# A change to a kernel

A Trainium2 kernel in raw Bass. Each change is traced through the code before it is run; then its result is given, and at the end why.

## The inputs

From the reference program:

~~~python
kernel_name = 'mk_dlrm_tower_d1_rec_r8_78c79f'
~~~

The reference program's inputs, by name, type and shape:

~~~text
dense_ctx: float32 [2048, 16]
ids: int32 [2048, 32]
tbl_0: float32 [1250, 64]
tbl_1: float32 [1250, 64]
tbl_2: float32 [125000, 64]
tbl_3: float32 [1250, 64]
tbl_4: float32 [1250, 64]
tbl_5: float32 [1250, 64]
tbl_6: float32 [1000, 64]
tbl_7: float32 [12500, 64]
tbl_8: float32 [1000, 64]
tbl_9: float32 [1000, 64]
tbl_10: float32 [1250, 64]
tbl_11: float32 [125000, 64]
tbl_12: float32 [125000, 64]
tbl_13: float32 [12500, 64]
tbl_14: float32 [12500, 64]
tbl_15: float32 [12500, 64]
tbl_16: float32 [12500, 64]
tbl_17: float32 [1000, 64]
tbl_18: float32 [1000, 64]
tbl_19: float32 [1250, 64]
tbl_20: float32 [1000, 64]
tbl_21: float32 [1250, 64]
tbl_22: float32 [1250, 64]
tbl_23: float32 [12500, 64]
tbl_24: float32 [1000, 64]
tbl_25: float32 [12500, 64]
tbl_26: float32 [1000, 64]
tbl_27: float32 [12500, 64]
tbl_28: float32 [1000, 64]
tbl_29: float32 [1000, 64]
tbl_30: float32 [1000, 64]
tbl_31: float32 [1000, 64]
W_top1: float32 [512, 512]
b_top1: float32 [512]
W_top2: float32 [512, 256]
b_top2: float32 [256]
W_top3: float32 [256, 1]
~~~

## The kernel

This version passes the check below.

~~~python
from contextlib import ExitStack
import numpy as np
import concourse.bass as bass
from concourse import mybir
F32 = mybir.dt.float32
BF16 = mybir.dt.bfloat16
I32 = mybir.dt.int32
U32 = mybir.dt.uint32
ALU = mybir.AluOpType
ACT = mybir.ActivationFunctionType
AX = mybir.AxisListType
P = 128
BATCH = 2048
D = 64
TILES = BATCH // P
GROUPS = 4
GT = TILES // GROUPS
GB = GT * P
ROWS = [1250, 1250, 125000, 1250, 1250, 1250, 1000, 12500, 1000, 1000, 1250, 125000, 125000, 12500, 12500,
        12500, 12500, 1000, 1000, 1250, 1000, 1250, 1250, 12500, 1000, 12500, 1000, 12500, 1000, 1000, 1000, 1000]
FIELDS = len(ROWS)
NMID = 5
NFIRST = 2
HOT_RING = 10
ADDED = (0, 1)
NSLOT = 5
SLOTS_OF = ((0,), (1,), (2, 3), (4, 2), (3, 0))
SMALL = sorted((f for f in range(FIELDS) if ROWS[f] < 2000), key=lambda f: -ROWS[f])
MIDDLE = [f for f in range(FIELDS) if 2000 <= ROWS[f] < 20000]
LARGE = [f for f in range(FIELDS) if ROWS[f] >= 20000]
GATHERED = LARGE + MIDDLE[NMID:]
NSMALL, NBIG = len(SMALL), len(GATHERED)
NSTREAM = NSMALL + NMID
ORDER = SMALL + GATHERED[:NFIRST] + MIDDLE[:NMID] + GATHERED[NFIRST:]
BIG0 = NSMALL
MID0 = NSMALL + NFIRST
LAST0 = MID0 + NMID
assert (NSMALL, NBIG, MID0, LAST0, FIELDS) == (21, 6, 23, 28, 32)
HALF = P // 2
QA, QB = 20, 16
PACKS_A = -(-sum(ROWS[f] > HALF * QB for f in SMALL) // 2)
PACKS_B = -(-(NSMALL - 2 * PACKS_A) // 2)
PACKS = PACKS_A + PACKS_B
NA, NB = 2 * PACKS_A, NSMALL - 2 * PACKS_A
SROWS = PACKS_A * QA + PACKS_B * QB
CA_COLS = NA * QA
SCOLS = CA_COLS + NB * QB
SCOLS_PAD = 2 * SROWS
CHUNKS = 4
CROWS = SROWS // CHUNKS
QM = -(-12500 // P)
DH = D // 2
SLOT = QM * DH
assert SROWS == 2 * QM and CROWS * D == SLOT and SLOT <= 2 * 2048
assert HOT_RING == 2 * NMID
assert QA * HALF >= 1250 and QB * HALF >= 1000
Q = [QA] * NA + [QB] * NB + [QM] * NMID
FROWS = 3 * NSTREAM + 2
FPAD = 96
ONE = 3 * NSTREAM
assert FROWS <= FPAD
FEAT_BATCHES = [(0, GT), (GT, TILES - GT)]
FEAT_BANKS = [(0, 0, GT), (1, 0, GT), (0, GT, 6), (0, GT + 6, 6), (1, GT, 6), (1, GT + 6, 6)]
FEAT_NEEDS = [1, 2, 3, 3, 4, 4]
FEAT_BESIDE = {9: (2, 3), 12: (4, 5)}
DENSE = 16
H1, H2 = 512, 256
K1 = FIELDS * (FIELDS - 1) // 2 + DENSE
EARLY = K1 // 2
KE = EARLY // P
MT1, MT2 = H1 // P, H2 // P
MAGIC = 1.5 * 2.0 ** 23
def early_columns():
    c = [(i, 10 + j) for i in range(10) for j in range(10)]
    for a in (0, 10):
        c += [(a + i, a + 5 + j) for i in range(5) for j in range(5)]
    for d in range(1, 5):
        c += [(5 * b + i, 5 * b + i + d) for b in range(4) for i in range(5 - d)]
    c += [(i, 20) for i in range(20)]
    c += [(i, 21) for i in range(21)]
    return c + [(i, 22) for i in range(9)]
def late_columns():
    c = [(i, 22) for i in range(9, 22)]
    c += [(i, MID0 + m) for m in range(5) for i in range(MID0)]
    c += [(MID0 + i, MID0 + i + d) for d in range(1, 5) for i in range(5 - d)]
    return c + [(i, j) for j in range(28, FIELDS) for i in range(j)]
C_RECT, C_SQ, C_DIAG, C_20, C_21, C_22 = 16, 116, 166, 206, 226, 247
L_MID, L_DIAG, L_ROWS = 13, 128, 138
assert len(early_columns()) + DENSE == EARLY and len(late_columns()) == K1 - EARLY
assert len(set(early_columns() + late_columns())) == K1 - DENSE
def pack_span(k):
    if k < PACKS_A:
        return 2 * QA * k, 2 * QA * (k + 1)
    a = CA_COLS + 2 * QB * (k - PACKS_A)
    return a, min(a + 2 * QB, SCOLS)
NI = PACKS + GT
SMALL_HOTS = GROUPS * NI
SMALL_PICKS = TILES
AHEAD = 36
PICK_RING = 4
FIRST_PICK = 10
MID_PICKS = GROUPS * NMID
SUMMED_AFTER = (3, 4, 2, 6, 8)
SPLIT_AFTER = (2, 3, 1, 4, 5)
PIECES = sum(len(x) for x in SLOTS_OF)
def hots_beside(g, m):
    n = HOT_RING
    u = g * MT1 + m
    return [j for j in range(n) if 1 + j * (MT1 * GROUPS - 4) // n == u]
def first_picks(g, m):
    j = g * MT1 + m - FIRST_PICK
    return [j] if 0 <= j < NMID else []
def late_hot(g, m):
    j = HOT_RING + g * NMID + m
    return [j] if g < GROUPS - 2 else []
def h1_columns(m):
    return [slice(0, GB)] if m < MT1 - 1 else [slice(0, GB // 2), slice(GB // 2, GB)]
TAKES_BESIDE = ((0, 1), (2,), (3,), (4,))
def h1_pieces(g, m, half):
    return (MT1 + 1) * g + m + 1 + (half if m == MT1 - 1 else 0)
def l1_done(u):
    return MT1 * (u + 1) if u < GROUPS else MT1 * GROUPS + (MT1 + MT2) * (u - GROUPS) + MT1
def dlrm_tower(nc, dense, ids, qconst, hotc, maskc, small, mids, big, w1, b1, w2, b2, w3, out):
    ctx = ExitStack()
    with ctx:
        def sb(name, shape, dt):
            return ctx.enter_context(nc.sbuf_tensor(name, shape, dt))
        def ps(name, shape, dt=F32):
            return ctx.enter_context(nc.psum_tensor(name, shape, dt))
        def sem(name):
            return ctx.enter_context(nc.semaphore(name))
        slots = sb("slots", [P, NSLOT, SLOT], F32)
        lot = sb("lot", [P, CHUNKS * SLOT], F32)
        small_sb = lot[:, :].rearrange("p (r d) -> p r d", d=D)
        h1part = lot[:, 0:MT1 * BATCH].rearrange("p (u m b) -> p u m b", u=GROUPS, m=MT1)
        h1T = lot[:, MT1 * BATCH:MT1 * BATCH + 2 * MT1 * GB].rearrange("p (u m b) -> p u m b", u=2, m=MT1)
        n_ft = TILES * FPAD // 2
        featA, featB = (slots[:, NSLOT - 1, i * n_ft:(i + 1) * n_ft].bitcast(BF16).rearrange(
            "p (t f) -> p t f", t=TILES) for i in (0, 1))
        n_id = TILES * NSTREAM
        tmp = [slots[:, NSLOT - 1, 2 * n_ft + i * n_id:2 * n_ft + (i + 1) * n_id].rearrange(
            "p (t f) -> p t f", t=TILES) for i in range(3)]
        assert 2 * n_ft + 3 * n_id <= SLOT
        tail = slots[:, :, :].rearrange("p s c -> p (s c)")[:, 0:6 * H2]
        h2 = tail[:, 0:4 * H2].rearrange("p (r t j) -> p r t j", r=2, t=2)
        b2_sb, w3_sb = tail[:, 4 * H2:5 * H2], tail[:, 5 * H2:6 * H2]
        ids_sb = sb("ids_sb", [P, TILES, FIELDS], I32)
        q_sb = sb("q_sb", [P, 2 * NSTREAM + QM], F32)
        lom = sb("lom", [P, TILES, NMID], F32)
        iota = q_sb[:, 2 * NSTREAM:2 * NSTREAM + QM]
        featAT = sb("featAT", [FPAD, BATCH], BF16)
        w2_sb = sb("w2_sb", [P, H1 // P, H2], F32)
        feat_rows = sb("feat_rows", [P, BATCH // 2], F32)
        featBT = feat_rows[0:FPAD, :].bitcast(BF16)
        hotc_sb = sb("hotc_sb", [FPAD, (PACKS + NMID) * P], BF16)
        maskc_sb = sb("maskc_sb", [FPAD, SCOLS], BF16)
        ident = sb("ident", [P, P], F32)
        identb = sb("identb", [P, P], BF16)
        sums = sb("sums", [P, SROWS], F32)
        both = sb("both", [P, 2 * SCOLS_PAD], F32)
        wide, wrest = both[:, 0:SCOLS_PAD], both[:, SCOLS_PAD:2 * SCOLS_PAD]
        wlast = sb("wlast", [P, SCOLS_PAD], BF16)
        msums = sb("msums", [P, NMID, QM], F32)
        mrest = both[:, 0:NMID * QM].rearrange("p (k q) -> p k q", k=NMID)
        assert NMID * QM <= 2 * SCOLS_PAD
        mlast = sb("mlast", [P, NMID, QM], BF16)
        def upper(x):
            return x.bitcast(BF16).rearrange("p (c h) -> p c h", h=2)[:, :, 1]
        parts = [upper(wide[:, :]), upper(wrest[:, :]), wlast[:, :]]
        mparts = [[upper(msums[:, r, :]), upper(mrest[:, r, :]), mlast[:, r, :]] for r in range(NMID)]
        n_hot = PACKS * GB // 2
        area = sb("area", [P, 2 * n_hot], F32)
        hot_at = (0, n_hot, CHUNKS * SLOT - 2 * n_hot, CHUNKS * SLOT - n_hot)
        assert hot_at[2] >= (GROUPS - 1) * MT1 * GB
        hots = [(area, area, lot, lot)[g][:, hot_at[g]:hot_at[g] + n_hot].bitcast(BF16).rearrange(
            "p (k b) -> p k b", k=PACKS) for g in range(GROUPS)]
        zE = area[:, 0:TILES * EARLY].rearrange("p (t k) -> p t k", t=TILES)
        zL = area[:, TILES * EARLY:TILES * EARLY + GT * EARLY].rearrange("p (t k) -> p t k", t=GT)
        rows = sb("rows", [P, NFIRST, TILES, D], F32)
        hotm = sb("hotm", [P, HOT_RING, GB], BF16)
        mask_z = sb("mask_z", [P, 2 * KE * GB], F32)
        masks = mask_z[:, 0:GT * SCOLS].bitcast(BF16).rearrange("p (r t c) -> p r t c", r=2, t=GT)
        prods = sb("prods", [P, GT * SCOLS], F32)
        prod = prods[:, :].rearrange("p (t c) -> p t c", t=GT)
        n_last = (NBIG - NFIRST) * GT * D
        rows_a, rows_b = feat_rows[:, 0:n_last], prods[:, 0:n_last]
        assert n_last <= min(BATCH // 2, GT * SCOLS)
        n_h2 = 6 * H2
        rows_last = [x.rearrange("p (f t d) -> p f t d", f=NBIG - NFIRST, t=GT) for x in [rows_a, rows_b] + [
            slots[:, :, :].rearrange("p s c -> p (s c)")[:, n_h2 + g * n_last:n_h2 + (g + 1) * n_last]
            for g in range(GROUPS - 2)]]
        assert n_h2 + (GROUPS - 2) * n_last <= NSLOT * SLOT
        unread = sb("unread", [P, 2, GT, QM], BF16)
        s = sb("s", [P, TILES, FIELDS], F32)
        dense_sb = sb("dense_sb", [P, TILES, DENSE], F32)
        zT = mask_z[:, :].rearrange("p (u c b) -> p u c b", u=2, c=KE)
        w1_sb = sb("w1_sb", [P, K1 // P, H1], F32)
        b1_sb = sb("b1_sb", [P, MT1], F32)
        y_sb = sb("y_sb", [P, TILES], F32)
        psD = ps("psD", [P, 3, 512])
        psL = ps("psL", [P, 2, 512])
        psZ = ps("psZ", [P, 1, 512])
        psH = ps("psH", [P, 2, 512])
        def pick_bank(n):
            return (psL[:, 0, :], psL[:, 1, :], psH[:, 0, :], psH[:, 1, :])[n % PICK_RING]
        d_ids = sem("d_ids")
        d_q = sem("d_q")
        d_const = sem("d_const")
        d_dense = sem("d_dense")
        d_small = [sem(f"d_small{c}") for c in range(CHUNKS)]
        d_mid = [[sem(f"d_mid{k}_{i}") for i in range(len(SLOTS_OF[k]))] for k in range(NMID)]
        d_added = {k: sem(f"d_added{k}") for k in ADDED}
        d_w1 = sem("d_w1")
        d_w2 = sem("d_w2")
        d_vec = sem("d_vec")
        d_big = [[sem(f"d_big{f}_{g}") for g in range(GROUPS)] for f in range(NBIG)]
        d_out = sem("d_out")
        ident_zero = sem("ident_zero")
        ident_ready = sem("ident_ready")
        chain = sem("chain")
        feat_ready = sem("feat_ready")
        featT_done = sem("featT_done")
        featT_copied = sem("featT_copied")
        dist_done = sem("dist_done")
        hot_done = sem("hot_done")
        small_summed = sem("small_summed")
        mid_summed = sem("mid_summed")
        parts_ready = sem("parts_ready")
        mparts_ready = sem("mparts_ready")
        picked = sem("picked")
        taken = sem("taken")
        zE_ready = sem("zE_ready")
        zL_body = sem("zL_body")
        zL_ready = sem("zL_ready")
        zT_done = sem("zT_done")
        zT_copied = sem("zT_copied")
        h_done = sem("h_done")
        part_copied = sem("part_copied")
        h1_added = sem("h1_added")
        h1_ready = sem("h1_ready")
        h2_ready = sem("h2_ready")
        y_made = sem("y_made")
        d_last = sem("d_last")
        block = ctx.enter_context(nc.Block())
        @block.sync
        def _(sp):
            sp.dma_start(ids_sb[:, :, :], ids).then_inc(d_ids, 16)
            sp.dma_start(q_sb[:, :], qconst).then_inc(d_q, 16)
            for c in range(CHUNKS):
                sp.dma_start(lot[:, c * SLOT:(c + 1) * SLOT],
                             small[:, c * SLOT:(c + 1) * SLOT]).then_inc(d_small[c], 16)
            for k in ADDED:
                sp.dma_start(slots[:, SLOTS_OF[k][0], :], mids[k][:, 0, :]).then_inc(d_mid[k][0], 16)
            sp.dma_start(dense_sb[:, :, :], dense).then_inc(d_dense, 16)
            sp.dma_start(b1_sb[:, :], b1).then_inc(d_vec, 16)
            def mid_half(k, i):
                sp.dma_start(slots[:, SLOTS_OF[k][i], :], mids[k][:, i, :]).then_inc(d_mid[k][i], 16)
            places = [(k, i) for k in range(NMID) for i in range(len(SLOTS_OF[k]))]
            for n, (k, i) in enumerate(places):
                if n == NSLOT - 1:
                    sp.wait_ge(featT_done, len(FEAT_BANKS))
                if n >= NSLOT:
                    sp.wait_ge(mid_summed, n - NSLOT + 1)
                if k not in ADDED:
                    mid_half(k, i)
                if n == 3:
                    sp.dma_start(w1_sb[:, :, :], w1).then_inc(d_w1, 16)
                    sp.dma_start(w2_sb[:, :, :], w2).then_inc(d_w2, 16)
            sp.wait_ge(mid_summed, PIECES)
            sp.dma_start(b2_sb, b2).then_inc(d_last, 16)
            sp.dma_start(w3_sb, w3).then_inc(d_last, 16)
            sp.wait_ge(y_made, TILES)
            sp.dma_start(out, y_sb[:, :]).then_inc(d_out, 16)
            sp.wait_ge(d_out, 16)
        @block.gpsimd
        def _(pool):
            pool.memset(ident[:, :], 0.0).then_inc(ident_zero, 1)
            pool.memset(identb[:, :], 0.0).then_inc(ident_zero, 1)
            pool.wait_ge(ident_zero, 2)
            for m in (identb, ident):
                pool.affine_select(out=m[:, :], in_=m[:, :], compare_op=ALU.not_equal, fill=1.0, base=0,
                                   pattern=[[-1, P]], channel_multiplier=1).then_inc(ident_ready, 1)
            pool.wait_ge(d_ids, 16)
            def gather(f, t):
                pool.indirect_dma_start(
                    out=rows[:, f, t, :] if f < NFIRST else rows_last[t // GT][:, f - NFIRST, t % GT, :], out_offset=None, in_=big[f],
                    in_offset=bass.IndirectOffsetOnAxis(
                        ap=ids_sb[:, t, NSTREAM + f:NSTREAM + f + 1].bitcast(U32), axis=0),
                ).then_inc(d_big[f][t // GT], 16)
            def add_half_rows(k):
                pool.wait_ge(d_mid[k][0], 16)
                pool.dma_start(slots[:, SLOTS_OF[k][0], :], mids[k][:, 1, :], accum_op=ALU.add,
                               max_dma_last_dim=2 * SLOT).then_inc(d_added[k], 16)
            def four(f, g):
                for t in range(g * GT, (g + 1) * GT):
                    gather(f, t)
            four(0, 0)
            pool.wait_ge(featT_done, len(FEAT_BANKS))
            four(1, 0)
            pool.wait_ge(dist_done, 24)
            four(0, 1)
            pool.wait_ge(dist_done, 33)
            four(1, 1)
            for k in ADDED:
                add_half_rows(k)
            for n, (g, f) in enumerate(((2, 0), (2, 1), (3, 0), (3, 1))):
                pool.wait_ge(picked, 3 + GT * n)
                four(f, g)
            pool.wait_ge(picked, SMALL_PICKS)
            step = 0
            for g in range(GROUPS):
                if g == 1:
                    pool.wait_ge(zE_ready, 2)
                if g == 2:
                    pool.wait_ge(mid_summed, PIECES)
                    step = l1_done(GROUPS - 1) + 1
                for f in range(NFIRST, NBIG):
                    if step:
                        pool.wait_ge(h_done, step if g >= 2 else min(step, l1_done(GROUPS - 1)))
                    four(f, g)
                    step += 2 if g == 0 else 1 + (f - NFIRST) % 2
        @block.scalar
        def _(act):
            n = 0
            act.dma_start(hotc_sb[:, :], hotc).then_inc(d_const, 16)
            act.dma_start(maskc_sb[:, :], maskc).then_inc(d_const, 16)
            def copy_feat(i):
                which, t0, nt = FEAT_BANKS[i]
                act.wait_ge(featT_done, i + 1)
                act.activation((featAT, featBT)[which][:, t0 * P:(t0 + nt) * P],
                               psH[0:FPAD, i % 2, :].bitcast(BF16)[:, 0:nt * P], ACT.Copy).then_inc(featT_copied, 1)
            def indicator(dst, cols, tiles=None):
                nonlocal n
                act.wait_ge(dist_done, n + 1)
                src = psD[:, n % 3, 0:cols]
                if tiles:
                    src = src.rearrange("p (t q) -> p t q", t=tiles)
                act.activation(dst, src, ACT.Relu, bias=1.0, scale=-1.0).then_inc(hot_done, 1)
                n += 1
            def small_hot(g, i):
                if g == 2 and i == 0:
                    act.wait_ge(small_summed, CHUNKS)
                if g >= 2 and i == PACKS:
                    act.wait_ge(taken, GT * (g - 1))
                if i < PACKS:
                    indicator(hots[g][:, i, :], GB)
                else:
                    indicator(masks[:, g % 2, i - PACKS, :], SCOLS)
            def mid_hot(j):
                if j >= HOT_RING:
                    act.wait_ge(picked, SMALL_PICKS + j - HOT_RING + 1)
                indicator(hotm[:, j % HOT_RING, :], GB)
            def copy_zT(u, c):
                if u >= 2:
                    act.wait_ge(h_done, l1_done(u - 2))
                act.wait_ge(zT_done, u * KE + c + 1)
                act.activation(zT[:, u % 2, c, :], psZ[:, 0, :], ACT.Copy).then_inc(zT_copied, 1)
            def early_part(u):
                for m in range(MT1):
                    for j in hots_beside(u, m):
                        mid_hot(j)
                    act.wait_ge(h_done, MT1 * u + m + 1)
                    act.activation(h1part[:, u, m, :], psH[:, (MT1 * u + m) % 2, :], ACT.Identity,
                                   bias=b1_sb[:, m:m + 1]).then_inc(part_copied, 1)
                    if u + 1 < GROUPS and m >= MT1 - KE:
                        copy_zT(u + 1, m - (MT1 - KE))
            for i in (0, 1):
                copy_feat(i)
            for g in range(GROUPS):
                for i in range(NI):
                    if g == 0 and i in FEAT_BESIDE:
                        for bank in FEAT_BESIDE[i]:
                            copy_feat(bank)
                    small_hot(g, i)
            act.wait_ge(d_vec, 16)
            act.wait_ge(taken, SMALL_PICKS)
            for c in range(KE):
                copy_zT(0, c)
            for g in range(GROUPS):
                early_part(g)
            for c in range(KE):
                copy_zT(GROUPS, c)
            for g in range(GROUPS):
                for m in range(MT1):
                    for i, b in enumerate(h1_columns(m)):
                        act.wait_ge(h1_added, h1_pieces(g, m, i))
                        act.activation(h1T[:, g % 2, m, b], h1T[:, g % 2, m, b], ACT.Relu).then_inc(h1_ready, 1)
                    for j in late_hot(g, m):
                        mid_hot(j)
                for j in late_hot(g, MT1):
                    mid_hot(j)
                if g + 1 < GROUPS:
                    for c in range(KE):
                        copy_zT(GROUPS + g + 1, c)
        @block.vector
        def _(dve):
            v = nc.vector
            done = [0]
            def link(ins):
                done[0] += 1
                ins.then_inc(chain, 1)
                dve.wait_ge(chain, done[0])
            for ft in (featA, featB):
                v.memset(ft[:, :, ONE:FPAD], 1.0)
            link(v.memset(wide[:, :], 0.0))
            dve.wait_ge(d_ids, 16)
            dve.wait_ge(d_q, 16)
            def features(ft, t0, nt):
                x, x1, x2 = (ft[:, t0:t0 + nt, i * NSTREAM:(i + 1) * NSTREAM] for i in range(3))
                sq = tmp[2][:, t0:t0 + nt, :]
                link(v.tensor_tensor(sq, x, x, ALU.mult))
                link(v.tensor_copy(x1, sq))
                v.tensor_tensor(x2, sq, x1, ALU.subtract).then_inc(feat_ready, 1)
            for b, (t0, nt) in enumerate(FEAT_BATCHES):
                tt = slice(t0, t0 + nt)
                q_b = q_sb[:, 0:NSTREAM].unsqueeze(1).to_broadcast([P, nt, NSTREAM])
                rq_b = q_sb[:, NSTREAM:2 * NSTREAM].unsqueeze(1).to_broadcast([P, nt, NSTREAM])
                raw, hi = ids_sb[:, tt, 0:NSTREAM], featA[:, tt, 0:NSTREAM]
                link(v.scalar_tensor_tensor(out=tmp[0][:, tt, :], in0=raw, scalar=0.5, in1=rq_b, op0=ALU.add,
                                            op1=ALU.mult))
                link(v.tensor_scalar(tmp[1][:, tt, :], tmp[0][:, tt, :], -0.5, MAGIC, ALU.add, ALU.add))
                link(v.tensor_scalar_add(hi, tmp[1][:, tt, :], -MAGIC))
                features(featA, t0, nt)
                link(v.tensor_tensor(tmp[0][:, tt, :], hi, q_b, ALU.mult))
                link(v.tensor_tensor(featB[:, tt, 0:NSTREAM], raw, tmp[0][:, tt, :], ALU.subtract))
                v.tensor_tensor(lom[:, tt, :], raw[:, :, NSMALL:NSTREAM], tmp[0][:, tt, NSMALL:NSTREAM], ALU.subtract)
                features(featB, t0, nt)
            def halves(x, half, width):
                pp = slice(half * HALF, (half + 1) * HALF)
                na = width * QA * PACKS_A
                return [x[pp, c0:c1].rearrange("p (k h q) -> p k h q", h=width, q=q)[:, :, half % width, :]
                        for c0, c1, q in ((0, na, QA), (na, width * SROWS, QB))]
            def split_small():
                for half in (0, 1):
                    for ab in (0, 1):
                        last = v.tensor_copy(halves(wide, half, 2)[ab], halves(sums, half, 1)[ab])
                link(last)
                link(v.tensor_tensor(wrest[:, :], wide[:, :], parts[0], ALU.subtract))
                v.tensor_tensor(wlast[:, :], wrest[:, :], parts[1], ALU.subtract).then_inc(parts_ready, 1)
            def small_take(g):
                dve.wait_ge(hot_done, NI * (g + 1))
                for t in range(GT):
                    n = g * GT + t
                    dve.wait_ge(picked, n + 1)
                    v.tensor_tensor(prod[:, t, :], pick_bank(n)[:, 0:SCOLS], masks[:, g % 2, t, :],
                                    ALU.mult).then_inc(taken, 1)
                dve.wait_ge(taken, GT * (g + 1))
                tt = slice(g * GT, (g + 1) * GT)
                v.reduce_sum(s[:, tt, 0:NA], prod[:, :, 0:CA_COLS].rearrange("p t (f q) -> p t f q", q=QA),
                             axis=AX.X)
                link(v.reduce_sum(s[:, tt, NA:NSMALL],
                                  prod[:, :, CA_COLS:SCOLS].rearrange("p t (f q) -> p t f q", q=QB), axis=AX.X))
            def mid_sum(k, i):
                r = slots[:, SLOTS_OF[k][i], :]
                if k in ADDED:
                    dve.wait_ge(d_added[k], 16)
                    v.reduce_sum(msums[:, k, :], r.rearrange("p (r d) -> p r d", d=DH), axis=AX.X).then_inc(mid_summed, 1)
                else:
                    dve.wait_ge(d_mid[k][i], 16)
                    v.reduce_sum(msums[:, k, i * QM // 2:(i + 1) * QM // 2], r.rearrange("p (r d) -> p r d", d=D),
                                 axis=AX.X).then_inc(mid_summed, 1)
            def mid_parts(k):
                dve.wait_ge(mid_summed, SUMMED_AFTER[k])
                link(v.tensor_tensor(mrest[:, k, :], msums[:, k, :], mparts[k][0], ALU.subtract))
                v.tensor_tensor(mlast[:, k, :], mrest[:, k, :], mparts[k][1], ALU.subtract).then_inc(mparts_ready, 1)
            def mid_take(j):
                g, k = divmod(j, NMID)
                n = SMALL_PICKS + j
                dve.wait_ge(picked, n + 1)
                dve.wait_ge(taken, n - 1)
                for t in range(GT):
                    tile = g * GT + t
                    last = v.scalar_tensor_tensor(out=unread[:, n % 2, t, :], in0=iota, scalar=lom[:, tile, k:k + 1],
                                                  in1=psL[:, n % 2, t * QM:(t + 1) * QM],
                                                  op0=ALU.is_equal, op1=ALU.mult,
                                                  accum_out=s[:, tile, MID0 + k:MID0 + k + 1])
                last.then_inc(taken, 1)
            def big_rows(f, g0, g1):
                for g in range(g0, g1):
                    dve.wait_ge(d_big[f][g], 16 * GT)
                tt = slice(g0 * GT, g1 * GT)
                link(v.reduce_sum(s[:, tt, BIG0 + f:BIG0 + f + 1], rows[:, f, tt, :], axis=AX.X))
            def outer(dst, tt, i0, ni, j0, nj):
                nt = tt.stop - tt.start
                return v.tensor_tensor(dst.rearrange("p t (i j) -> p t i j", j=nj),
                                       s[:, tt, i0:i0 + ni].unsqueeze(3).to_broadcast([P, nt, ni, nj]),
                                       s[:, tt, j0:j0 + nj].unsqueeze(2).to_broadcast([P, nt, ni, nj]), ALU.mult)
            def by_one(dst, tt, i0, ni, j):
                nt = tt.stop - tt.start
                return v.tensor_tensor(dst, s[:, tt, i0:i0 + ni],
                                       s[:, tt, j:j + 1].to_broadcast([P, nt, ni]), ALU.mult)
            def diagonal(dst, tt, i0, nb, b, d):
                x = s[:, tt, i0:i0 + nb * b].rearrange("p t (k i) -> p t k i", i=b)
                return v.tensor_tensor(dst.rearrange("p t (k i) -> p t k i", i=b - d),
                                       x[:, :, :, 0:b - d], x[:, :, :, d:b], ALU.mult)
            def early_small(tt):
                v.tensor_copy(zE[:, tt, 0:DENSE], dense_sb[:, tt, :])
                outer(zE[:, tt, C_RECT:C_SQ], tt, 0, 10, 10, 10)
                outer(zE[:, tt, C_SQ:C_SQ + 25], tt, 0, 5, 5, 5)
                outer(zE[:, tt, C_SQ + 25:C_DIAG], tt, 10, 5, 15, 5)
                c = C_DIAG
                for d in range(1, 5):
                    diagonal(zE[:, tt, c:c + 4 * (5 - d)], tt, 0, 4, 5, d)
                    c += 4 * (5 - d)
                by_one(zE[:, tt, C_20:C_21], tt, 0, 20, 20)
            def early_big(tt):
                by_one(zE[:, tt, C_21:C_22], tt, 0, 21, 21)
                by_one(zE[:, tt, C_22:EARLY], tt, 0, 9, 22).then_inc(zE_ready, 1)
            def early_group(g):
                tt = slice(g * GT, (g + 1) * GT)
                for f in range(NFIRST):
                    big_rows(f, g, g + 1)
                early_big(tt)
            def late_body(g):
                tt = slice(g * GT, (g + 1) * GT)
                by_one(zL[:, :, 0:L_MID], tt, 9, 13, 22)
                v.tensor_tensor(zL[:, :, L_MID:L_DIAG].rearrange("p t (j i) -> p t j i", i=MID0),
                                s[:, tt, MID0:MID0 + 5].unsqueeze(3).to_broadcast([P, GT, 5, MID0]),
                                s[:, tt, 0:MID0].unsqueeze(2).to_broadcast([P, GT, 5, MID0]),
                                ALU.mult).then_inc(zL_body, 1)
            def late_last(g):
                tt = slice(g * GT, (g + 1) * GT)
                for f in range(NFIRST, NBIG):
                    dve.wait_ge(d_big[f][g], 16 * GT)
                link(v.reduce_sum(s[:, tt, LAST0:FIELDS].rearrange("p t f -> p f t"), rows_last[g],
                                  axis=AX.X))
                c = L_DIAG
                for d in range(1, 5):
                    diagonal(zL[:, :, c:c + 5 - d], tt, MID0, 1, 5, d)
                    c += 5 - d
                for j in range(28, FIELDS):
                    last = by_one(zL[:, :, c:c + j], tt, 0, j, j)
                    c += j
                last.then_inc(zL_ready, 1)
            def late_z(g):
                if g:
                    dve.wait_ge(zT_done, KE * (GROUPS + g))
                dve.wait_ge(taken, SMALL_PICKS + NMID * (g + 1))
                late_body(g)
                late_last(g)
            def add_half(g, m):
                if g >= 2 and m == 0:
                    dve.wait_ge(h_done, l1_done(GROUPS + g - 2) + MT2)
                n = l1_done(GROUPS + g) - MT1 + m
                dve.wait_ge(h_done, n + 1)
                if g == 0 and m == 0:
                    dve.wait_ge(part_copied, MT1 * GROUPS)
                for b in h1_columns(m):
                    v.tensor_tensor(h1T[:, g % 2, m, b], psH[:, n % 2, b], h1part[:, g, m, b],
                                    ALU.add).then_inc(h1_added, 1)
            second = slice(TILES // 2, TILES)
            def outputs(g, m):
                n = l1_done(GROUPS + g) + m
                dve.wait_ge(h_done, n + 1)
                if g == 0 and m == 0:
                    dve.wait_ge(d_last, 32)
                u = MT2 * g + m
                if u >= 2:
                    dve.wait_ge(y_made, 2 * (u - 1))
                v.tensor_tensor(h2[:, m, :, :], psH[:, n % 2, :].rearrange("p (t j) -> p t j", t=2),
                                b2_sb.unsqueeze(1).to_broadcast([P, 2, H2]), ALU.add).then_inc(h2_ready, 1)
                dve.wait_ge(h2_ready, u + 1)
                for t in (0, 1):
                    tile = g * GT + 2 * m + t
                    v.scalar_tensor_tensor(out=h2[:, m, t, :], in0=h2[:, m, t, :], scalar=0.0, in1=w3_sb,
                                           op0=ALU.max, op1=ALU.mult,
                                           accum_out=y_sb[:, tile:tile + 1]).then_inc(y_made, 1)
            for c in range(CHUNKS):
                dve.wait_ge(d_small[c], 16)
                rr = slice(c * CROWS, (c + 1) * CROWS)
                v.reduce_sum(sums[:, rr], small_sb[:, rr, :], axis=AX.X).then_inc(small_summed, 1)
            dve.wait_ge(small_summed, CHUNKS)
            split_small()
            small_take(0)
            mid_sum(2, 0)
            small_take(1)
            mid_sum(2, 1)
            small_take(2)
            dve.wait_ge(d_dense, 16)
            early_small(slice(0, GT))
            early_group(0)
            small_take(3)
            early_small(slice(GT, 2 * GT))
            early_group(1)
            mid_parts(2)
            early_small(second)
            mid_sum(0, 0)
            mid_parts(0)
            mid_sum(1, 0)
            mid_parts(1)
            early_group(2)
            mid_sum(3, 0)
            early_group(3)
            mid_sum(3, 1)
            mid_parts(3)
            mid_take(0)
            mid_take(1)
            mid_sum(4, 0)
            mid_take(2)
            mid_take(3)
            mid_sum(4, 1)
            mid_parts(4)
            mid_take(4)
            late_z(0)
            for g in range(GROUPS):
                for m in range(MT1):
                    add_half(g, m)
                    if g + 1 < GROUPS:
                        for k in TAKES_BESIDE[m]:
                            mid_take((g + 1) * NMID + k)
                if g + 1 < GROUPS:
                    late_z(g + 1)
                outputs(g, 0)
                outputs(g, 1)
        @block.tensor
        def _(pe):
            t_ = nc.tensor
            pe.wait_ge(ident_ready, 2)
            def feat_bank(i):
                which, t0, nt = FEAT_BANKS[i]
                pe.wait_ge(feat_ready, FEAT_NEEDS[i])
                if i >= 2:
                    pe.wait_ge(featT_copied, i - 1)
                o = psH[0:FPAD, i % 2, :].bitcast(BF16)
                for t in range(nt):
                    last = t_.transpose(o[:, t * P:(t + 1) * P], (featA, featB)[which][:, t0 + t, :], identb[:, :])
                last.then_inc(featT_done, 1)
            nd = 0
            def dist_bank():
                nonlocal nd
                if nd >= 3:
                    pe.wait_ge(hot_done, nd - 2)
                nd += 1
                return psD[:, (nd - 1) % 3, :]
            def small_dist(g, i):
                o = dist_bank()
                if i < PACKS:
                    t_.matmul(o, hotc_sb[:, i * P:(i + 1) * P], featAT[:, g * GB:(g + 1) * GB],
                              start=True, stop=True).then_inc(dist_done, 1)
                else:
                    c = (g * GT + i - PACKS) * P
                    t_.matmul(o[:, 0:SCOLS], featBT[:, c:c + P], maskc_sb[:, 0:SCOLS],
                              start=True, stop=True).then_inc(dist_done, 1)
            def mid_dist(j):
                g, k = divmod(j, NMID)
                t_.matmul(dist_bank(), hotc_sb[:, (PACKS + k) * P:(PACKS + k + 1) * P],
                          featAT[:, g * GB:(g + 1) * GB], start=True, stop=True).then_inc(dist_done, 1)
            def small_pick(g, t):
                if t == 0:
                    pe.wait_ge(hot_done, NI * g + PACKS)
                n = g * GT + t
                if n >= PICK_RING:
                    pe.wait_ge(taken, n - PICK_RING + 1)
                for k in range(PACKS):
                    c0, c1 = pack_span(k)
                    for i in range(3):
                        last = t_.matmul(pick_bank(n)[:, c0:c1], hots[g][:, k, t * P:(t + 1) * P],
                                         parts[i][:, c0:c1], start=(i == 0), stop=(i == 2))
                last.then_inc(picked, 1)
            def mid_pick(j):
                g, k = divmod(j, NMID)
                pe.wait_ge(hot_done, SMALL_HOTS + j + 1)
                if g == 0:
                    pe.wait_ge(mparts_ready, SPLIT_AFTER[k])
                n = SMALL_PICKS + j
                pe.wait_ge(taken, n - 1)
                for t in range(GT):
                    for i in range(3):
                        last = t_.matmul(psL[:, n % 2, t * QM:(t + 1) * QM], hotm[:, j % HOT_RING, t * P:(t + 1) * P],
                                         mparts[k][i], start=(i == 0), stop=(i == 2))
                last.then_inc(picked, 1)
            def transposes(u, c):
                z = zE[:, u * GT:(u + 1) * GT, :] if u < GROUPS else zL
                if u < GROUPS and c == 0:
                    pe.wait_ge(zE_ready, u + 1)
                if u >= GROUPS:
                    pe.wait_ge(zL_body if c == 0 else zL_ready, u - GROUPS + 1)
                n = u * KE + c
                if n >= 1:
                    pe.wait_ge(zT_copied, n)
                for t in range(GT):
                    last = t_.transpose(psZ[:, 0, t * P:(t + 1) * P], z[:, t, c * P:(c + 1) * P], ident[:, :])
                last.then_inc(zT_done, 1)
            def h_bank_free(n):
                r = n - 2
                if r < 0:
                    pe.wait_ge(taken, SMALL_PICKS)
                    return
                if r < MT1 * GROUPS:
                    pe.wait_ge(part_copied, r + 1)
                    return
                g, i = divmod(r - MT1 * GROUPS, MT1 + MT2)
                if i < MT1:
                    pe.wait_ge(h1_added, h1_pieces(g, i, 1))
                else:
                    pe.wait_ge(h2_ready, g * MT2 + i - MT1 + 1)
            def layer1(u, m):
                n = l1_done(u) - MT1 + m
                h_bank_free(n)
                k0 = 0 if u < GROUPS else KE
                for c in range(KE):
                    pe.wait_ge(zT_copied, u * KE + c + 1)
                    last = t_.matmul(psH[:, n % 2, :], w1_sb[:, k0 + c, m * P:(m + 1) * P], zT[:, u % 2, c, :],
                                     start=(c == 0), stop=(c == KE - 1))
                last.then_inc(h_done, 1)
            def layer2(g, m, t0, t1):
                n = l1_done(GROUPS + g) + m
                if t0 == 0:
                    h_bank_free(n)
                for t in range(t0, t1):
                    for c in range(MT1):
                        pe.wait_ge(h1_ready, h1_pieces(g, c, m))
                        b = (2 * m + t) * P
                        last = t_.matmul(psH[:, n % 2, t * H2:(t + 1) * H2], h1T[:, g % 2, c, b:b + P],
                                         w2_sb[:, c, :], start=(c == 0), stop=(c == MT1 - 1))
                if t1 == 2:
                    last.then_inc(h_done, 1)
            feat_bank(0)
            feat_bank(1)
            pe.wait_ge(d_const, 32)
            pe.wait_ge(featT_copied, 2)
            for i in range(NI):
                if i in FEAT_BESIDE:
                    for bank in FEAT_BESIDE[i]:
                        feat_bank(bank)
                small_dist(0, i)
            pe.wait_ge(featT_copied, len(FEAT_BANKS))
            for n_d in range(NI, AHEAD):
                small_dist(*divmod(n_d, NI))
            pe.wait_ge(parts_ready, 1)
            for n_p in range(SMALL_PICKS):
                small_pick(*divmod(n_p, GT))
                for n_d in range(AHEAD + 2 * n_p, min(AHEAD + 2 * n_p + 2, SMALL_HOTS)):
                    small_dist(*divmod(n_d, NI))
            pe.wait_ge(d_w1, 16)
            for c in range(KE):
                transposes(0, c)
            for g in range(GROUPS):
                for m in range(MT1):
                    for j in hots_beside(g, m):
                        mid_dist(j)
                    layer1(g, m)
                    if g + 1 < GROUPS and m >= MT1 - KE:
                        transposes(g + 1, m - (MT1 - KE))
                    for j in first_picks(g, m):
                        mid_pick(j)
            pe.wait_ge(d_w2, 16)
            for c in range(KE):
                transposes(GROUPS, c)
            for g in range(GROUPS):
                for m in range(MT1):
                    layer1(GROUPS + g, m)
                    if g + 1 < GROUPS:
                        for k in TAKES_BESIDE[m]:
                            mid_pick((g + 1) * NMID + k)
                    for j in late_hot(g, m):
                        mid_dist(j)
                layer2(g, 0, 0, 2)
                for j in late_hot(g, MT1):
                    mid_dist(j)
                if g + 1 < GROUPS:
                    transposes(GROUPS + g + 1, 0)
                layer2(g, 1, 0, 1)
                if g + 1 < GROUPS:
                    transposes(GROUPS + g + 1, 1)
                layer2(g, 1, 1, 2)
def lookup_constants(bf16):
    q = np.array(Q, np.float32)
    qconst = np.concatenate([q, 1.0 / q, np.arange(QM, dtype=np.float32)]).astype(np.float32)
    qconst = np.ascontiguousarray(np.broadcast_to(qconst[None], (P, 2 * NSTREAM + QM)))
    def columns(field_of, k_of):
        n = len(k_of)
        c = np.zeros((FPAD, n), np.float32)
        for col in range(n):
            f, k = field_of[col], k_of[col]
            if f is None:
                c[ONE, col] = 4.0
                continue
            c[f, col] = -2.0 * k
            c[NSTREAM + f, col] = 1.0
            c[2 * NSTREAM + f, col] = 1.0
            high = float(np.float32(k * k).astype(bf16))
            c[ONE, col] = high
            c[ONE + 1, col] = k * k - high
        return c.astype(bf16)
    f_hot, k_hot = [], []
    for pack in range(PACKS):
        for half in (0, 1):
            f = 2 * pack + half
            f_hot += [f if f < NSMALL else None] * HALF
            k_hot += list(range(HALF))
    for m in range(NMID):
        f_hot += [NSMALL + m] * P
        k_hot += list(range(P))
    f_mask = [f for f in range(NSMALL) for _ in range(Q[f])]
    k_mask = [k for f in range(NSMALL) for k in range(Q[f])]
    return qconst, columns(f_hot, k_hot), columns(f_mask, k_mask)
def kernel(**inputs):
    import ml_dtypes
    import concourse.bacc as _bacc
    from concourse import mybir as _mybir
    from concourse.bass_utils import run_bass_kernel_spmd as _run
    def arr(name):
        return np.asarray(inputs[name])
    def padded(f, parts, q):
        t = arr(f"tbl_{f}")
        full = np.zeros((parts * q, D), t.dtype)
        full[:t.shape[0]] = t
        return full.reshape(parts, q * D)
    qconst, hotc, maskc = lookup_constants(ml_dtypes.bfloat16)
    small = []
    for pack in range(PACKS):
        q = QA if pack < PACKS_A else QB
        pair = [padded(SMALL[f], HALF, q) if f < NSMALL else np.zeros((HALF, q * D), np.float32)
                for f in (2 * pack, 2 * pack + 1)]
        small.append(np.concatenate(pair))
    first = [i * (2 * FIELDS - 1 - i) // 2 for i in range(FIELDS)]
    rows = list(range(K1 - DENSE, K1))
    for i, j in early_columns() + late_columns():
        a, b = sorted((ORDER[i], ORDER[j]))
        rows.append(first[a] + b - a - 1)
    arrays = {
        "dense": arr("dense_ctx").reshape(P, TILES, DENSE),
        "ids": arr("ids")[:, SMALL + MIDDLE[:NMID] + GATHERED].reshape(P, TILES, FIELDS),
        "qconst": qconst, "hotc": hotc, "maskc": maskc,
        "small": np.concatenate(small, axis=1),
    }
    for k in range(NMID):
        arrays[f"mid{k}"] = padded(MIDDLE[k], P, QM)
        if k in ADDED:
            arrays[f"mid{k}"] = arrays[f"mid{k}"].reshape(P, QM, 2, DH).transpose(0, 2, 1, 3)
        arrays[f"mid{k}"] = arrays[f"mid{k}"].reshape(P, 2, SLOT)
    for n, f in enumerate(GATHERED):
        arrays[f"big{n}"] = arr(f"tbl_{f}")
    arrays["w1"] = arr("W_top1")[rows].reshape(K1 // P, P, H1).transpose(1, 0, 2)
    arrays["b1"] = arr("b_top1").reshape(MT1, P).T
    arrays["w2"] = arr("W_top2").reshape(MT1, P, H2).transpose(1, 0, 2)
    arrays["b2"] = np.broadcast_to(arr("b_top2").reshape(1, H2), (P, H2))
    arrays["w3"] = np.broadcast_to(arr("W_top3").reshape(1, H2), (P, H2))
    arrays = {k: np.ascontiguousarray(a) for k, a in arrays.items()}
    nc = _bacc.Bacc("TRN2", target_bir_lowering=False, num_devices=1)
    ap = {k: nc.dram_tensor(f"in_{k}", a.shape, _mybir.dt.from_np(a.dtype), kind="ExternalInput").ap()
          for k, a in arrays.items()}
    out = nc.dram_tensor("out_y", (P, TILES), _mybir.dt.float32, kind="ExternalOutput").ap()
    dlrm_tower(nc, ap["dense"], ap["ids"], ap["qconst"], ap["hotc"], ap["maskc"], ap["small"],
               [ap[f"mid{k}"] for k in range(NMID)], [ap[f"big{n}"] for n in range(NBIG)],
               ap["w1"], ap["b1"], ap["w2"], ap["b2"], ap["w3"], out)
    r = _run(nc, [{f"in_{k}": a for k, a in arrays.items()}], core_ids=[0])
    return np.asarray(r.results[0]["out_y"]).reshape(BATCH, 1)
~~~

## The check

Each version is built for the chip and then run in the instruction-level simulator with its race detector on. The run must end, and the outputs must be finite and agree with the reference within bounds. A version can fail by a data race, a semaphore race, a deadlock, NaN or inf, wrong values, a read of memory that it has not written, or a refusal by the build. The simulator fills memory that was never written with NaN and refuses most reads of bytes that still belong to an earlier tile.

## Change 1, to the kernel above

~~~diff
--- before.py
+++ after.py
@@ -557,6 +557,17 @@
                 u = MT2 * g + m
                 if u >= 2:
                     dve.wait_ge(y_made, 2 * (u - 1))
+                if g == GROUPS - 1 and m == MT2 - 1:
+                    for t in (0, 1):
+                        dve.wait_ge(h_done, n + 1 + t)
+                        v.tensor_tensor(h2[:, m, t, :], psH[:, n % 2, t * H2:(t + 1) * H2], b2_sb,
+                                        ALU.add).then_inc(h2_ready, 1)
+                        dve.wait_ge(h2_ready, u + 1 + t)
+                        tile = g * GT + 2 * m + t
+                        v.scalar_tensor_tensor(out=h2[:, m, t, :], in0=h2[:, m, t, :], scalar=0.0, in1=w3_sb,
+                                               op0=ALU.max, op1=ALU.mult,
+                                               accum_out=y_sb[:, tile:tile + 1]).then_inc(y_made, 1)
+                    return
                 v.tensor_tensor(h2[:, m, :, :], psH[:, n % 2, :].rearrange("p (t j) -> p t j", t=2),
                                 b2_sb.unsqueeze(1).to_broadcast([P, 2, H2]), ALU.add).then_inc(h2_ready, 1)
                 dve.wait_ge(h2_ready, u + 1)
@@ -713,7 +724,9 @@
                         b = (2 * m + t) * P
                         last = t_.matmul(psH[:, n % 2, t * H2:(t + 1) * H2], h1T[:, g % 2, c, b:b + P],
                                          w2_sb[:, c, :], start=(c == 0), stop=(c == MT1 - 1))
-                if t1 == 2:
+                    if g == GROUPS - 1 and m == MT2 - 1:
+                        last.then_inc(h_done, 1)
+                if t1 == 2 and not (g == GROUPS - 1 and m == MT2 - 1):
                     last.then_inc(h_done, 1)
             feat_bank(0)
             feat_bank(1)
~~~

### Trace

1. The diff, hunk by hunk.
- `outputs`, VectorE: for g = 3, m = 1 only, the one whole-bank add becomes two adds of `H2` = 256 columns. Each add is preceded by `wait_ge(h_done, n + 1 + t)` and followed by its own `h2_ready` increment, wait, multiply and `y_made` increment, and then `return`. It touches `psH[:, n % 2]`, `h2[:, 1]`, `b2_sb`, `w3_sb`, `y_sb`, `h_done`, `h2_ready` and `y_made`.
- `layer2`, TensorE: for g = 3, m = 1, `last.then_inc(h_done, 1)` runs after each t. The old increment at `t1 == 2` is excluded for that pair only.

2. Numbers for `h_done`. `l1_done(7)` = 4·4 + 6·3 + 4 = 38, so for g = 3, m = 1, n = 39 and the bank is `psH[:, 1, :]`. Before this piece the count is 39: 16 from the early groups, 3·6 from the first three late groups, 4 from the last layer 1, and 1 from `layer2(3, 0, 0, 2)`. `layer2(3, 1, 0, 1)` has t = 0 only and raises the count to 40. `layer2(3, 1, 1, 2)` has t = 1 and raises it to 41, and the excluded increment adds nothing. VectorE waits for 40 and then 41. Both values are reached, each by one particular increment from the same engine.

3. Could another wait on `h_done` now be met by a wrong increment? The largest other wait is `outputs(3, 0)` with n + 1 = 39, which the shifted increments do not touch. ScalarE's `copy_zT` waits at most for `l1_done(5)` = 26, and Pool's waits are capped or sit below that. The extra increment is the last of the kernel, so no count is displaced.

4. `h2_ready` and `y_made`. Here u = 7. Seven earlier adds leave `h2_ready` at 7. The t = 0 add makes 8, matching `wait_ge(h2_ready, u + 1 + t)` = 8, and the t = 1 add makes 9, matching 9. No `h_bank_free` wait follows, since no later layer piece exists. `y_made` is at 14 after u = 6, and the two multiplies bring it to 16 = `TILES`, which `sp.wait_ge(y_made, TILES)` needs. No deadlock comes from the counts.

5. Are the SBUF writes to `h2[:, 1]` ordered against earlier readers? Their last readers are the multiplies of u = 5, increments 11 and 12 of `y_made`. `dve.wait_ge(y_made, 2 * (u - 1))` waits for 12. The t = 1 add writes `h2[:, 1, 1, :]`, which is disjoint from the t = 0 multiply's `h2[:, 1, 0, :]`. Each multiply reads its own half after the `h2_ready` wait. `b2_sb` and `w3_sb` arrived before `wait_ge(d_last, 32)` in the first output call.

6. Operand legality. `h2[:, m, t, :]`, `psH[:, n % 2, t * H2:(t + 1) * H2]` and `b2_sb` are all [128, 256] fp32. Only one tensor input is in PSUM, which VectorE permits. The output is fp32 in SBUF. The shapes agree.

7. Data inside the bank: can the t = 1 group spoil the finished t = 0 sums? Its first matmul has `start=(c == 0)`. The Trainium skill's PSUM page says that such a flag clears `has_written` bits over the bank and leaves the data. The t = 0 group has already taken its four matmuls, since matmuls complete in program order, so its values stand. The columns 0:256 and 256:512 are disjoint. Values on paper are right.

8. Who owns bank 1 of `psH` while VectorE reads it? The TensorE order at the tail is:
- `layer2(3, 1, 0, 1)`: four matmuls into `psH[:, 1, 0:256]`, then `h_done` = 40.
- `late_hot(3, MT1)` ran earlier and is empty. `if g + 1 < GROUPS` is false for g = 3, so no `transposes` stand between the two calls.
- `layer2(3, 1, 1, 2)`: `t0 == 0` is false, so there is no `h_bank_free`. Its only waits are `pe.wait_ge(h1_ready, h1_pieces(3, c, 1))`.

9. Do those waits hold TensorE back until VectorE has read? `h1_pieces(3, c, 1)` is 16, 17, 18, 20 for c = 0..3, and the t = 0 half already waited for exactly these same values. They are all met, so the four t = 1 matmuls into `psH[:, 1, 256:512]` issue straight behind the t = 0 matmuls.

10. VectorE's side: after `outputs(3, 0)` and `wait_ge(y_made, 12)`, it needs only `h_done` = 40. It then reads `psH[:, 1, 0:256]` over all 128 partitions. Nothing makes it wait for 41 before this first read, and nothing makes TensorE wait for the read: no `h2_ready` or `y_made` wait stands in `layer2` with `t0` = 1. A TensorE write and a VectorE read of one 2 KiB bank, in all four quadrants, are therefore unordered.

11. Does disjointness of columns rescue this? The Trainium skill's PSUM page says no: two engines on the same bank and quadrant at the same time raise `PSUM_COLLISION`, whether they touch the same bytes or disjoint columns, and the guard has to be by bank. Before the edit, `h_done` rose only after t = 1 finished, and that ordered the whole bank.

12. How likely is actual overlap? VectorE may be late, because it first runs the add and two multiplies of `outputs(3, 0)` after `h_done` = 39. TensorE meanwhile runs eight more fp32 matmuls of 256 columns. Whichever finishes first, no semaphore orders the pair, so a detector that works by ordering sees it on every schedule. A detector that works by exact bytes would see disjoint columns and accept it. That is the remaining uncertainty.

13. A brief look at whether other places let a second engine into an open bank: `h1_columns` splits VectorE's add only after the bank's full `h_done`, and `h_bank_free` uses `h1_pieces(g, i, 1)`, the second half. The `psL` takes follow `picked`, which rises after the last matmul of the bank. The new access is unlike these.

14. Weighing: semaphore counts, values, initialisation, shapes and ends all hold. The one fault is the unordered use of `psH` bank 1 by the t = 1 matmuls and VectorE's t = 0 add. The forecast is a data race reported as a PSUM bank conflict, with a pass possible only if the check looks at bytes rather than banks.

Verdict before the run: it fails with a data race (chance of passing: 12 in 100).

### Result

The version failed with a data race.

~~~text
PsumBankConflict: PSUM bank conflict (core 0): DVE READ(psH) and the earlier PE WRITE(psH) both use PSUM bank 7, partitions 0-31, and nothing orders them: the earlier instruction is PE instruction #1072 and engine DVE is only synchronized with PE instructions through #1068.
Prior Instruction I-2635 :  PE Matmult wait:S[h1_ready]>=20 out=[dt.float32@psH_set+768:[[1024, 128], [1, 256]]] in=[dt.float32@w2_sb_set+768:[[1024, 128], [1, 256]], dt.float32@lot_set+12160:[[12544, 128], [1, 128]]] start_tensor_calc=False stop_tensor_calc=True tile_size=(128, 128) tile_position=(0, 0)  update:S[h_done]++1
Current Instruction I-1205 : DVE TensorTensor wait:S[h_done]>=40 out=[dt.float32@slots_set+512:[[15680, 128], [1, 256]]] in=[dt.float32@psH_set+512:[[1024, 128], [1, 256]], dt.float32@slots_set+1024:[[15680, 128], [1, 256]]] op=AluOpType.add  update:S[h2_ready]++1
~~~

## Trying a fix

Step 10 found it: the DVE read at `psH_set+512`, waiting for `h_done` >= 40, shares bank 7 with the PE write at `psH_set+768`, PE instruction #1072. A repair must give the t = 1 sums another bank, so that both halves still overlap.

~~~diff
--- before.py
+++ after.py
@@ -561,5 +561,5 @@
                     for t in (0, 1):
                         dve.wait_ge(h_done, n + 1 + t)
-                        v.tensor_tensor(h2[:, m, t, :], psH[:, n % 2, t * H2:(t + 1) * H2], b2_sb,
+                        v.tensor_tensor(h2[:, m, t, :], (psH[:, n % 2, 0:H2], psL[:, 0, 0:H2])[t], b2_sb,
                                         ALU.add).then_inc(h2_ready, 1)
                         dve.wait_ge(h2_ready, u + 1 + t)
@@ -720,8 +720,12 @@
                     h_bank_free(n)
                 for t in range(t0, t1):
+                    o = psH[:, n % 2, t * H2:(t + 1) * H2]
+                    if g == GROUPS - 1 and m == MT2 - 1 and t == 1:
+                        pe.wait_ge(taken, SMALL_PICKS + MID_PICKS)
+                        o = psL[:, 0, 0:H2]
                     for c in range(MT1):
                         pe.wait_ge(h1_ready, h1_pieces(g, c, m))
                         b = (2 * m + t) * P
-                        last = t_.matmul(psH[:, n % 2, t * H2:(t + 1) * H2], h1T[:, g % 2, c, b:b + P],
+                        last = t_.matmul(o, h1T[:, g % 2, c, b:b + P],
                                          w2_sb[:, c, :], start=(c == 0), stop=(c == MT1 - 1))
                     if g == GROUPS - 1 and m == MT2 - 1:
~~~

The t = 0 add reads `psH` bank 1 while t = 1 writes `psL` bank 0, and the t = 1 add waits for `h_done` 41. The reused bank is free once `taken` reaches 16 + 20 = 36, its final count, which `late_z(3)` already required, so no deadlock follows. No PSUM space is added. The remaining risk is a semaphore or ordering fault that the bank conflict hid. Chance of passing: 93 in 100.

The patched version passed the check.

The run confirms that separate banks close the conflict and that the counts still end; the patched version was not run on a chip. The patch cures the fault and keeps the split and its overlap. The `taken` wait adds no order: `late_z(3)` precedes the adds behind the `h1_ready` waits of t = 0, so it can go. "A repair must give the t = 1 sums another bank" is too narrow: moving the t = 0 sums would do too.

## Why change 1 failed

The PSUM page of the Trainium skill decides it: two engines on one bank and quadrant have to be ordered, even at disjoint columns. Before the change, `h_done` rose for this piece only after its t = 1 matmuls, so the whole bank was finished before VectorE read any of it.

On a chip the run could go wrong when the accesses overlap: the page gives `PSUM_COLLISION`, status 1004, and mostly wrong read data. How often they would overlap here was not measured.

The trace in hindsight. Steps 8 to 11 decided it, and they hold.

Step 3 is false in "Pool's waits are capped or sit below that", said after 26. The last gathers start from `step` = 17 at g = 2 and wait for 17, 18, 20, 21, 23, 24, 26 and 27, so the last wait is 27 and uncapped. It is still below 40, so the step's conclusion stands.

The result settles the doubt in step 12: the check compares banks and ordering, since it refused accesses to disjoint columns. The patched version passed with the halves in separate banks.

To carry over. When a semaphore increment is moved earlier so that a reader can start on part of a PSUM bank, check whether the writing engine still has matmuls for that same bank and the same 32-partition quadrants with no wait on the reader; disjoint columns do not help.
